# A change to a kernel

A Trainium2 kernel in raw Bass. Each change is traced through the code before it is run; then its result is given, and at the end why.

## The inputs

The reference program's inputs, by name, type and shape:

~~~text
x: float32 [32, 128, 128]
ctx_1024: float32 [32, 128, 128]
mask_BxS2_bf1: bool [32, 128]
mask_BxS_ik0: int32 [32, 128]
L0_xattn_Wq: float32 [128, 128]
L0_xattn_bq: float32 [128]
L0_xattn_Wk: float32 [128, 128]
L0_xattn_bk: float32 [128]
L0_xattn_Wv: float32 [128, 128]
L0_xattn_bv: float32 [128]
L0_xattn_Wo: float32 [128, 128]
L0_xattn_bo: float32 [128]
L0_ffn_w_gate: float32 [128, 8]
L0_ffn_w1: float32 [8, 128, 512]
L0_ffn_w2: float32 [8, 512, 128]
L1_xattn_Wq: float32 [128, 1024]
L1_xattn_Wkv: float32 [128, 2048]
L1_xattn_Wout: float32 [1024, 128]
L1_xattn_bout: float32 [128]
L1_ffn_w1: float32 [128, 512]
L1_ffn_b1: float32 [512]
L1_ffn_w2: float32 [512, 128]
L1_ffn_b2: float32 [128]
~~~

## The kernel

This version passes the check below. Parts that the changes do not touch are left out, as marked.

~~~python
import concourse.bass as bass
from concourse import mybir
from contextlib import ExitStack
FP32 = mybir.dt.float32
FP32R = mybir.dt.float32r
BF16 = mybir.dt.bfloat16
U8 = mybir.dt.uint8
U32 = mybir.dt.uint32
I32 = mybir.dt.int32
ALU = mybir.AluOpType
ACT = mybir.ActivationFunctionType
AXX = mybir.AxisListType.X
NB = 32
P = 128
NH = 16
G = 4
NU = NH // G
DH0 = P // NH
DH1 = 64
INNER = NH * DH1
PAIRS = INNER // P
NE = 8
HC = 4
REPS = 4
TILE = 2 * P
REGION = NB * P + TILE
MAX_TILES = 2 * NB * P // TILE + NE
EPS = 1e-5
FILL0 = 1e8
FILL1 = 1e6
def bf16_parts(value):
    import numpy as np
    parts, rest = [], np.float32(value)
    for _ in range(3):
        bits = np.array([rest], np.float32).view(np.uint32)
        part = ((bits + 0x7FFF + ((bits >> 16) & 1)) & 0xFFFF0000).astype(np.uint32).view(np.float32)[0]
        parts.append(float(part))
        rest = np.float32(rest - part)
    return parts
def over_steps(engine, step, first, last, ahead, behind=2, between=None, every=3):
    loop_start = (behind + 1) // 2
    loop_end = (NB - 1 - ahead) // 2
    for n in range(first, 2 * loop_start):
        step(n, n % 2)
    cuts = list(range(loop_start, loop_end, every)) + [loop_end] if between else [loop_start, loop_end]
    for k, (low, high) in enumerate(zip(cuts, cuts[1:])):
        if between:
            between(k)
        with engine.Fori(low, high) as i:
            step(i * 2, 0)
            step(i * 2 + 1, 1)
    if between:
        between(len(cuts) - 1)
    for n in range(2 * loop_end, last + 1):
        step(n, n % 2)
def exists(m):
    return not isinstance(m, int) or 0 <= m < NB
def loads(m, p):
    return 8 * (m - p) + 16
def is_sequence(k, m):
    return isinstance(m, int) and m == k
def upto(m, each=1, item=0):
    count = each * m + item + 1
    return min(count, each * NB) if isinstance(m, int) else count
def is_first(n):
    return isinstance(n, int) and n == -1
def wait(engine, semaphore, value):
    if isinstance(value, int) and value <= 0:
        return
    engine.wait_ge(semaphore, value)
def build(nc, x, ctx_in, mask_keys, mask_queries, wq0, bq0, wk0, bk0, wv0, bv0, wo0, bo0,
          gate_w, moe_w1, moe_w2, wq1, wkv1, wout1, bout1, ffn_w1, ffn_b1, ffn_w2, ffn_b2, out, c_dram, xs, ys):
    ctx = ExitStack()
    with ctx:
        def sb(name, shape, dt=FP32):
            return ctx.enter_context(nc.sbuf_tensor(name, shape, dt))
        def sem(name):
            return ctx.enter_context(nc.semaphore(name))
        v_dram = nc.dram_tensor("second_layer_values", (NB, P, INNER), FP32, kind="Internal").ap()
        ctx.enter_context(nc.allow_non_contiguous_dma(reason="small bias and weight layouts"))
        bank = [ctx.enter_context(nc.psum_tensor(f"bank{i}", [P, 512], FP32)) for i in range(8)]
        S_BANK, T_BANK = bank[0:2], bank[2:4]
        Y_BANK = (bank[4], bank[5], bank[6], bank[4])
        M_BANK, M2_BANK = bank[7], bank[5]
        O_BANK = bank[4][:, 3 * P:4 * P]
        FILL_BANK = bank[6]
        ident = sb("ident", [P, P])
        ones3 = sb("ones3", [P, P], BF16)
        one1 = sb("one1", [1, 1])
        ones_row = sb("ones_row", [P, 512], BF16)
        expo = sb("expo", [P, 1])
        iota_e = sb("iota_e", [P, NE])
        iota_t = sb("iota_t", [P, NB - 1])
        region = sb("region", [P, NE])
        upper = sb("upper", [P, P], BF16)
        onesb = sb("onesb", [P, P], BF16)
        zero = sb("zero", [P, P])
        X = sb("X", [P, NB, P])
# ... lines 99 to 106 left out
        brow_b = sb("brow_b", [1, 4, 3, P], BF16)
        brow = sb("brow", [P, 4, P], BF16)
        mk_bc = sb("mk_bc", [P, NB * P], U8)
        mk3 = sb("mk3", [3, NB * P], U8)
        mk_rows = sb("mk_rows", [P, NB * P], BF16)
        mq_i = sb("mq_i", [NB, P], I32)
        mq_f = sb("mq_f", [NB, 3, P])
        mq_b = sb("mq_b", [NB, 3, P], BF16)
        c_rows = sb("c_rows", [P, 2, P], BF16)
        YT = sb("YT", [P, 2, NH, P])
        VZ = YT[:, :, 0:PAIRS, :].rearrange("p a k (m w) -> p a (k m) w", w=DH1)
        KT1, QT1 = YT[:, :, 0:PAIRS, :], YT[:, :, PAIRS:, :]
        wqk1 = sb("wqk1", [P, 2, INNER])
        wv1 = sb("wv1", [P, INNER])
        wout = sb("wout", [P, PAIRS, P])
# ... lines 122 to 131 left out
        XN = sb("XN", [P, 2, P])
        CX = sb("CX", [P, 2, P])
        XCT = sb("XCT", [P, 2, 2, P])
        QF = sb("QF", [P, 2, NU, P])
        HF = sb("HF", [P, 2, NU, P])
        QS = sb("QS", [P, 2, NU, P], FP32R)
        QC, KC, PARTS = QF[:, 0, 0, :], QF[:, 1, 0, :], HF[:, 0, :, :]
        KBD = sb("KBD", [P, 2, NU, G, P], FP32R)
        wide = sb("wide", [P, 2 * 2 * PAIRS, P])
        XK = wide[:, 0:2, :]
        V_OUT = wide[:, PAIRS:2 * PAIRS, :].rearrange("p k s -> p (k s)")
        V1 = wide[:, 0:2 * PAIRS, :].rearrange("p (a k) s -> p a (k s)", a=2).rearrange("p a (h d) -> p a h d", h=NH)
        OT = wide[:, 2 * PAIRS:, :].rearrange("p (a k) s -> p a k s", a=2)
        OT0 = sb("OT0", [P, 2, P])
        RTS = sb("RTS", [P, P])
        RB = sb("RB", [P, P])
        nmx = sb("nmx", [P, 2, NH])
        den = sb("den", [P, 2, NH])
        rden = sb("rden", [P, 2, NH])
        PR = sb("PR", [P, NU, G * P])
        PTC = w1[:, 0:NU, :]
        PT0 = [YT[:, g // 2, PAIRS + 4 * (g % 2):PAIRS + 4 * (g % 2) + 4, :].rearrange("p j s -> p (j s)") for g in range(NU)]
        XND = sb("XND", [P, P])
        XDT = sb("XDT", [P, P])
        H = sb("H", [P, 2, HC, P])
# ... lines 157 to 178 left out
        XL, XT, YB = (PR[:, k, 0:TILE].rearrange("p (h s) -> p h s", h=2) for k in range(3))
        gidx = sb("gidx", [P, 2, 2], U32)
        GY = QF[:, 0, :, :].rearrange("p (a i) s -> p a i s", a=2)
        acc = QF[:, 1, 0:2, :]
        ld_bias, ld_mask, ld_w0, ld_w1, ld_ffn = (sem(s) for s in ("ld_bias", "ld_mask", "ld_w0", "ld_w1", "ld_ffn"))
        ld_bqk, ld_gate, ld_x0, ld_x1, ld_x2, ld_x3, ld_mk, ld_w2, ld_mq = (
            sem(s) for s in ("ld_bqk", "ld_gate", "ld_x0", "ld_x1", "ld_x2", "ld_x3", "ld_mk", "ld_w2", "ld_mq"))
        const_ready, pool_self, dve_self = (sem(s) for s in ("const_ready", "pool_self", "dve_self"))
        set_pe, set_copy, rows_moved, bd_zeroed = (sem(s) for s in ("set_pe", "set_copy", "rows_moved", "bd_zeroed"))
        rows_zeroed = sem("rows_zeroed")
        c_ready, c_stored = (sem(s) for s in ("c_ready", "c_stored"))
        wq_scaled, ld_kv = sem("wq_scaled"), sem("ld_kv")
        wo_strips = sem("wo_strips")
        parts_ready, out_stored = sem("parts_ready"), [sem("out_stored0"), sem("out_stored1")]
        def wait_apart(engine, *counts):
            counts = [(s, v if isinstance(v, int) else engine.to_reg(v)) for s, v in counts]
            engine.wait_ge(const_ready, 1)
            for s, v in counts:
                wait(engine, s, v)
        def names(prefix, words):
            return {w: sem(f"{prefix}_{w}") for w in words.split()}
        common = "stat var veps rstd xn ctx0 ctx1 tr xct "
        a = names("a", common + "kq v0 qc qh ql kc kh kl kw qw vc qs bd s mx e rd rb t pt0 pt1 pv rt rts oN o x pj pjv vst")
        c = names("c", common + "mask0 mask1 v0 v1 y yc s mx e rd nm t pt0 pt1 pv oT o x")
        rt = names("rt", "stat var veps rstd xn kept tr xct lg lgc top8 topi tope hot chosen cnt place next picked slots "
                         "placed sc0 sc1 zeroed zero0 counts tiles final gap egap")
        b = names("b", "xl tr xt h0 h1 hr0 hr1 y0 y1 yc0 yc1 st")
        mix = names("mix", "idx g0 g1 first done")
        d = names("d", "stat var veps rstd xn tr xct h hr y x")
        block = ctx.enter_context(nc.Block())
        x_v = x.rearrange("b s d -> s b d")
        flat_mask = mask_keys.rearrange("b s -> (b s)")
        def norm_dve_stats(dve, s, prev_x, m, p):
            if prev_x is not None:
                wait(dve, prev_x, m + 1)
            nc.vector.bn_stats(stats[:, p, :], X[:, m, :]).then_inc(s["stat"], 1)
            wait_apart(dve, (s["stat"], m + 1), (s["rstd"], m - 1))
            nc.vector.bn_aggr(mv[:, p, :], stats[:, p, :]).then_inc(s["var"], 1)
        def norm_pool(pool, s, m, p):
            p = 2 if s is d or s is rt else p
            wait_apart(pool, (s["var"], m + 1))
            nc.gpsimd.tensor_scalar(veps[:, p, :], mv[:, p, 1:2], EPS, None, ALU.add).then_inc(s["veps"], 1)
            wait(pool, s["veps"], m + 1)
            wait(pool, s["xn"], m if s is d or s is rt else m - 1)
            nc.gpsimd.tensor_tensor(rstd[:, p, :], veps[:, p, :], expo[:], ALU.pow).then_inc(s["rstd"], 1)
        def norm_dve_apply(dve, s, m, p):
            wait(dve, s["rstd"], m + 1)
            wait(dve, s["tr"], m - 1)
            nc.vector.tensor_scalar(XN[:, p, :], X[:, m, :], mv[:, p, 0:1], rstd[:, p, :],
                                    ALU.subtract, ALU.mult).then_inc(s["xn"], 1)
        def norm_alone_stats(dve, s, prev, m):
            wait_apart(dve, (prev, m + 1))
            nc.vector.bn_stats(stats[:, 2, :], X[:, bass.ds(m, 1), :].rearrange("p o d -> p (o d)")).then_inc(s["stat"], 1)
            wait_apart(dve, (s["stat"], m + 1), (s["rstd"], m))
            nc.vector.bn_aggr(mv[:, 2, :], stats[:, 2, :]).then_inc(s["var"], 1)
        def norm_alone_apply(dve, s, m):
            wait(dve, s["rstd"], m + 1)
            wait(dve, s["tr"], m)
            if s is rt:
                wait(dve, s["kept"], m)
            nc.vector.tensor_scalar(XND[:], X[:, bass.ds(m, 1), :].rearrange("p o d -> p (o d)"), mv[:, 2, 0:1],
                                    rstd[:, 2, :], ALU.subtract, ALU.mult).then_inc(s["xn"], 1)
        def load_ctx(sp, s, m, p):
            wait(sp, s["tr"], m - 1)
            sp.dma_start(CX[:, p, :], ctx_in[m]).then_inc(s[f"ctx{p}"], 16)
        def zero_last_tile(engine, e):
            fill = engine.value_load(fill_row[0:1, e:e + 1], min_val=e * REGION, max_val=e * REGION + NB * P)
            engine.dma_start(xs[bass.ds(fill, TILE), :].rearrange("(k p) d -> p k d", p=P),
                             zero[:].unsqueeze(1).broadcast_to([P, 2, P])).then_inc(rt["zero0" if e == 0 else "zeroed"], 16)
        def scale_pool(pool, s, m, p, g):
            wait(pool, s["rd"], NU * m + g + 1)
            unit = PR[:, g, :].rearrange("p (j k) -> p j k", j=G)
            nc.gpsimd.tensor_tensor(unit, unit, rden[:, p, G * g:G * g + G].unsqueeze(2).broadcast_to([P, G, P]),
                                    ALU.mult).then_inc(s["nm"], 1)
        def diagonal(p):
            first = VZ[:, p, 0:1, 0:DH0]
            return bass.AP(first.tensor, first.offset, [first.ap[0], [2 * DH1 + DH0, PAIRS], [DH1, 2], [1, DH0]])
        def spread(m_parity, operand):
            base = 2 * 4 * P * m_parity + 4 * P * operand
            return ys[base:base + 4 * P, :]
        @block.sync
        def _(sp):
# ... lines 261 to 285 left out
            def late_loads(k):
                piece[0] = k
                if k == 0:
                    sp.dma_start(X[:, 26:, :], x_v[:, 26:, :]).then_inc(ld_x3, 16)
                if k == 2:
                    sp.dma_start(ys[2 * NB * P:, :].rearrange("(k p) d -> p k d", p=P),
                                 zero[:].unsqueeze(1).broadcast_to([P, 2 * NE, P])).then_inc(rt["zeroed"], 16)
                    sp.dma_start(fb1[:], ffn_b1.rearrange("(c p) -> p c", p=P)).then_inc(ld_ffn, 16)
# ... lines 294 to 312 left out
            def step0(n, p):
                q = 1 - p
                if exists(n + 3):
                    load_ctx(sp, a, n + 3, q)
                if isinstance(n, int):
                    early_loads(n)
                if exists(n + 1):
                    if isinstance(n, int) and n + 1 < 2:
                        sp.wait_ge(bd_zeroed, n + 2)
                    wait_apart(sp, (a["kw"], 16 * (n + 2)), (a["s"], NU * (n)))
                    for j in range(G):
                        rows = spread(q, 1).rearrange("(g j x) s -> j x g s", g=NU, j=G)[j]
                        sp.dma_start(KBD[32 * j:32 * j + 32, q, :, j, :].bitcast(FP32), rows).then_inc(a["bd"], 16)
                    wait_apart(sp, (a["qw"], 32 * (n + 2)), (a["s"], NU * (n)))
                    sp.dma_start(QS[:, q, :, :].bitcast(FP32),
                                 spread(q, 0).rearrange("(g x) s -> x g s", g=NU)).then_inc(a["qs"], 16)
                if exists(n + 2):
                    wait_apart(sp, (a["kl"], n + 3), (a["bd"], 16 * G * (n + 1)))
                    sp.dma_start(spread(p, 1).rearrange("(c o i) s -> c o i s", o=2, i=2),
                                 PARTS[:, 0:2, :].unsqueeze(1).broadcast_to([P, 2, 2, P])).then_inc(a["kw"], 16)
                if exists(n + 1):
                    wait_apart(sp, (a["pjv"], 2 * (n + 2)))
                    sp.dma_start(v_dram[n + 1], V_OUT).then_inc(a["vst"], 16)
                if exists(n + 2):
                    wait_apart(sp, (a["ql"], n + 3), (a["qs"], 16 * (n + 1)))
                    for o in range(2):
                        sp.dma_start(spread(p, 0).rearrange("(c o i) s -> o c i s", o=2, i=2)[o],
                                     PARTS[:, 2 + o, :].unsqueeze(1).broadcast_to([P, 2, P])).then_inc(a["qw"], 16)
                if not isinstance(n, int):
                    load_piece(n)
                if isinstance(n, int) and n == -2:
                    sp.wait_ge(rows_zeroed, 1)
                    sp.wait_ge(parts_ready, 1)
                    for r in range(3):
                        sp.dma_start(brow[r:r + 1, :, :], brow_b[0:1, :, r, :]).then_inc(rows_moved, 16)
            over_steps(sp, step0, -3, NB + 3, 3, 4, late_loads, 2)
            sp.wait_ge(c_ready, 1)
            sp.dma_start(c_dram, mq_b[:]).then_inc(c_stored, 16)
            sp.wait_ge(c_stored, 16)
            sp.wait_ge(rows_zeroed, 5)
            sp.wait_ge(rows_zeroed, 3)
            sp.wait_ge(rt["counts"], 1)
            zero_last_tile(sp, 0)
            sp.wait_ge(rt["tiles"], 1)
            first = sp.value_load(tile_start[0:1, 0:1], min_val=0, max_val=MAX_TILES)
            for e in range(NE):
# ... lines 359 to 366 left out
                with sp.Fori(first, last) as t:
                    row = nc.s_assert_within(t * TILE + shift, e * REGION, e * REGION + NB * P)
                    wait_apart(sp, (b["tr"], t))
                    sp.dma_start(XL, xs[bass.ds(row, TILE), :].rearrange("(p h) d -> p h d", h=2)).then_inc(b["xl"], 16)
                first = last
            total = first
# ... lines 373 to 376 left out
            def step1(n, p):
                if exists(n + 2):
                    load_ctx(sp, c, n + 2, p)
                if exists(n):
                    wait(sp, c["pv"], NU * (n - 1))
                    sp.dma_start(V1[:, p, :, :].rearrange("p h d -> p (h d)"), v_dram[n]).then_inc(c[f"v{p}"], 16)
                if exists(n + 1):
                    wait(sp, c["s"], NU * n)
                    for half in range(2):
                        sp.dma_start(c_rows[DH1 * half:DH1 * half + 3, 1 - p, :], c_dram[n + 1]).then_inc(c[f"mask{1 - p}"], 16)
                if exists(n - 2):
                    wait(sp, d["x"], n - 1)
                    sp.dma_start(out[n - 2], acc[:, p, :]).then_inc(out_stored[p], 16)
            over_steps(sp, step1, -2, NB + 1, 3)
            sp.wait_ge(out_stored[0], 8 * NB)
            sp.wait_ge(out_stored[1], 8 * NB)
        @block.gpsimd
        def _(pool):
            nc.gpsimd.memset(ident[:], 0.0).then_inc(pool_self, 1)
            nc.gpsimd.memset(patt[0:1, 3:], 0.0)
            for k in range(3):
# ... lines 398 to 403 left out
            nc.gpsimd.memset(ones3[:], 1.0)
            nc.gpsimd.memset(brow[:], 0.0).then_inc(rows_zeroed, 1)
            flat_kbd = KBD[:].rearrange("p a g j s -> p a (g j s)").bitcast(FP32)
            nc.gpsimd.memset(flat_kbd[:, 0, :], 0.0).then_inc(bd_zeroed, 1)
            def late_constants(n):
                if n == -3:
                    nc.gpsimd.memset(mk_rows[:].bitcast(FP32), 0.0).then_inc(rows_zeroed, 1)
                if n == -2:
                    nc.gpsimd.memset(flat_kbd[:, 1, :], 0.0).then_inc(bd_zeroed, 1)
                    nc.gpsimd.memset(zero[:], 0.0).then_inc(rows_zeroed, 1)
                    nc.gpsimd.iota(iota_e[:], [[1, NE]], base=0, channel_multiplier=0, allow_small_or_imprecise_dtypes=True)
                    nc.gpsimd.iota(iota_t[:], [[TILE, NB - 1]], base=TILE, channel_multiplier=0, allow_small_or_imprecise_dtypes=True)
                    nc.gpsimd.memset(onesb[:], 1.0)
                    nc.gpsimd.memset(upper[:], 1.0).then_inc(pool_self, 1)
                    nc.gpsimd.iota(next_row[:], [[REGION, NE]], base=0, channel_multiplier=0, allow_small_or_imprecise_dtypes=True)
                    nc.gpsimd.iota(region[:], [[REGION, NE]], base=0, channel_multiplier=0, allow_small_or_imprecise_dtypes=True)
                    pool.wait_ge(pool_self, 2)
                    nc.gpsimd.affine_select(out=upper[:], in_=upper[:], compare_op=ALU.is_gt, fill=0.0, base=0,
                                            pattern=[[1, P]], channel_multiplier=-1).then_inc(rows_zeroed, 1)
                if n == 1:
                    nc.gpsimd.memset(ones_row[:], 1.0)
                    nc.gpsimd.memset(c_rows[:], 0.0).then_inc(rows_zeroed, 1)
            def step0(n, p):
                q = 1 - p
                if exists(n - 1):
                    wait_apart(pool, (a["rd"], n), (a["rt"], n - 1))
                    nc.gpsimd.tensor_copy(RB[:].rearrange("p (t k d) -> p k t d", t=2, k=PAIRS),
                                          rden[:, q, :].rearrange("p (k t) -> p k t", k=PAIRS).unsqueeze(3)
                                          .broadcast_to([P, PAIRS, 2, DH0])).then_inc(a["rb"], 1)
                if exists(n - 2):
                    norm_pool(pool, rt, n - 2, p)
                if exists(n + 3):
                    norm_pool(pool, a, n + 3, q)
                if isinstance(n, int):
                    late_constants(n)
                if exists(n - 3):
                    wait_apart(pool, (rt["xn"], n - 2), *([(rt[f"sc{q}"], 2 * loads(n - 5, q))] if exists(n - 5) else []))
                    nc.gpsimd.tensor_copy(XK[:, q, :], XND[:]).then_inc(rt["kept"], 1)
                if exists(n - 4):
                    for k in range(2):
                        wait_apart(pool, (rt["placed"], n - 3), (rt["kept"], n - 3))
                        nc.gpsimd.indirect_dma_start(xs, bass.IndirectOffsetOnAxis(scat_idx[:, p, k:k + 1], 0), XK[:, p, :],
                                                     None).then_inc(rt[f"sc{p}"], 16)
# ... lines 447 to 455 left out
            def step1(n, p):
                if exists(n - 2):
                    norm_pool(pool, d, n - 2, p)
                if exists(n):
                    scale_pool(pool, c, n, p, 0)
                    scale_pool(pool, c, n, p, 1)
                if exists(n + 3):
                    g = n + 3
                    wait_apart(pool, (mix["done"], g - 1))
                    nc.gpsimd.tensor_copy(gidx[:, 1 - p, :].unsqueeze(2), slot[:, :, bass.ds(g, 1)]).then_inc(mix["idx"], 1)
                    wait_apart(pool, (mix["idx"], g + 1))
                    for i in range(2):
                        nc.gpsimd.indirect_dma_start(GY[:, 1 - p, i, :], None, ys,
                                                     bass.IndirectOffsetOnAxis(gidx[:, 1 - p, i:i + 1], 0)).then_inc(mix[f"g{1 - p}"], 16)
                if exists(n):
                    scale_pool(pool, c, n, p, 2)
                    scale_pool(pool, c, n, p, 3)
                if exists(n + 2):
                    norm_pool(pool, c, n + 2, p)
            over_steps(pool, step1, -3, NB + 1, 3)
        @block.scalar
        def _(act):
            for i, src in enumerate((bv0, bo0, bout1, ffn_b2)):
                act.dma_start(brow_f[0:1, i, 0, :], src.unsqueeze(0)).then_inc(ld_bias, 16)
            act.dma_start(X[:, 2:8, :], x_v[:, 2:8, :]).then_inc(ld_x1, 16)
            def read_xct(s, m, p, both, free_sem, free_count):
                M_BANK = M2_BANK if s is a else bank[7]
                act.wait_ge(s["tr"], m + 1)
                wait(act, free_sem, free_count)
                k = 2 if both else 1
                nc.scalar.activation(XCT[:, p, 0:k, :], M_BANK[:, 0:k * P].rearrange("p (k s) -> p k s", k=k),
                                     ACT.Copy).then_inc(s["xct"], 1)
            def exponentials(s, m, p, g):
                wait_apart(act, (s["mx"], NU * m + g + 1), (s["t"], NU * (m - 1) + g + 1))
                for j in range(G):
                    h = G * g + j
                    last = nc.scalar.activation(PR[:, g, j * P:(j + 1) * P], S_BANK[g % 2][:, j * P:(j + 1) * P], ACT.Exp,
                                                bias=nmx[:, p, h:h + 1], accum_out=den[:, p, h:h + 1])
                last.then_inc(s["e"], 1)
            def read_PT(s, m, g):
                act.wait_ge(s["t"], NU * m + g + 1)
                wait(act, s["pv"], NU * (m - 1) + g + 1)
                nc.scalar.activation(PTC[:, g, :] if s is c else PT0[g], T_BANK[g % 2][:], ACT.Copy).then_inc(s["pt1"], 1)
            def read_v_half(m, half):
                act.wait_ge(a["pj"], 2 * m + half + 1)
                if half == 0:
                    wait_apart(act, (a["vst"], 16 * m))
                nc.scalar.activation(V_OUT[:, 512 * half:512 * half + 512], bank[6][:], ACT.Copy).then_inc(a["pjv"], 1)
            def step0(n, p):
                q = 1 - p
                if exists(n + 2):
                    read_xct(a, n + 2, p, True, a["v0"], n + 1)
                if exists(n):
                    exponentials(a, n, p, 0)
                if exists(n + 1):
                    read_v_half(n + 1, 0)
                if exists(n):
                    exponentials(a, n, p, 1)
                if exists(n - 1):
                    read_PT(a, n - 1, 3)
                if exists(n + 1):
                    read_v_half(n + 1, 1)
                if exists(n - 1):
                    act.wait_ge(a["rt"], n)
                    wait(act, a["oN"], n - 1)
                    nc.scalar.activation(RTS[:], M2_BANK[:, 2 * P:3 * P], ACT.Copy).then_inc(a["rts"], 1)
                if exists(n):
                    exponentials(a, n, p, 2)
                if exists(n + 2):
                    act.wait_ge(a["qc"], n + 3)
                    wait(act, a["qw"], 32 * (n + 2))
                    nc.scalar.activation(PARTS[:, 2, :].bitcast(FP32R), QC, ACT.Copy).then_inc(a["qh"], 1)
                if exists(n):
                    exponentials(a, n, p, 3)
                    read_PT(a, n, 1)
                if exists(n + 1):
                    act.wait_ge(a["v0"], n + 2)
                    wait(act, a["pv"], NU * (n))
                    nc.scalar.activation(diagonal(q), bank[4][:, 2 * P:3 * P].rearrange("p (k t d) -> p k t d", k=PAIRS, t=2),
                                         ACT.Copy).then_inc(a["vc"], 1)
            over_steps(act, step0, -3, NB + 3, 3, 4)
            act.wait_ge(ld_w1, 12 * 16)
            nc.scalar.activation(wqk1[:, 0, :], wqk1[:, 0, :], ACT.Copy, scale=float(DH1) ** -0.5).then_inc(wq_scaled, 1)
            act.wait_ge(rt["gap"], 1)
            nc.scalar.activation(egap[:], gap[:], ACT.Exp).then_inc(rt["egap"], 1)
            act.wait_ge(rows_zeroed, 3)
            act.wait_ge(rt["counts"], 1)
            for e in range(1, NE):
                zero_last_tile(act, e)
            act.wait_ge(rt["tiles"], 1)
            total = act.value_load(tile_start[0:1, NE:NE + 1], min_val=NE, max_val=MAX_TILES)
            with act.Fori(0, total) as t:
                for k in range(2):
                    act.wait_ge(b[f"h{k}"], t + 1)
                    act.wait_ge(b[f"y{k}"], t)
                    nc.scalar.activation(H[:, k, :, :].rearrange("p c s -> p (c s)"), bank[k][:], ACT.Relu).then_inc(b[f"hr{k}"], 1)
            def step1(n, p):
                q, m = 1 - p, n + 1
                def read_heads(half):
                    act.wait_ge(c["pv"], NU * (n - 1) + 2 * half + 2)
                    wait(act, c["o"], n - 2)
                    nc.scalar.activation(OT[:, q, 4 * half:4 * half + 4, :].rearrange("p c s -> p (c s)"), bank[5 + half][:],
                                         ACT.Copy).then_inc(c["oT"], 1)
                if exists(m):
                    read_xct(c, m, q, True, c["y"], NU * (m - 1))
                if exists(n):
                    exponentials(c, n, p, 0)
                    exponentials(c, n, p, 1)
                if exists(n - 1):
                    read_PT(c, n - 1, 3)
                if exists(n):
                    exponentials(c, n, p, 2)
                if exists(n - 1):
                    read_heads(0)
                    read_heads(1)
                if exists(n):
                    exponentials(c, n, p, 3)
                    read_PT(c, n, 1)
            over_steps(act, step1, -2, NB + 1, 3)
        @block.vector
        def _(dve):
            chain = [0]
            def link(ins):
                chain[0] += 1
                ins.then_inc(dve_self, 1)
                dve.wait_ge(dve_self, chain[0])
            nc.vector.memset(VZ[:, 0], 0.0)
            def bias_rows():
                dve.wait_ge(ld_w2, 32)
                nc.vector.tensor_copy(XND[:].rearrange("p (t k d) -> p t k d", t=2, k=PAIRS),
                                      nat0[:, 3, :].rearrange("p (k t d) -> p t k d", k=PAIRS, t=2)).then_inc(wo_strips, 1)
                dve.wait_ge(ld_bias, 64)
                link(nc.vector.tensor_copy(brow_b[:, :, 0, :], brow_f[:, 0:4, 0, :]))
                link(nc.vector.tensor_tensor(brow_f[:, 0:4, 1, :], brow_f[:, 0:4, 0, :], brow_b[:, :, 0, :], ALU.subtract))
                link(nc.vector.tensor_copy(brow_b[:, :, 1, :], brow_f[:, 0:4, 1, :]))
                nc.vector.tensor_tensor(brow_b[:, :, 2, :], brow_f[:, 0:4, 1, :], brow_b[:, :, 1, :],
                                        ALU.subtract).then_inc(parts_ready, 1)
            def late_inputs(k):
                if k == 1:
                    dve.wait_ge(ld_x3, 48)
            def weights_and_masks(n):
# ... lines 597 to 604 left out
                if n == -1:
# ... lines 606 to 608 left out
                    link(nc.vector.tensor_copy(pcol[:], bank[2][:, 2 * P:2 * P + 1]))
                    dve.wait_ge(rows_zeroed, 2)
                    nc.vector.tensor_scalar(mk_rows[0:3, 0:4 * P], mk3[:, 0:4 * P], -1.0, pcol[0:3, 0:1],
                                            ALU.add, ALU.mult).then_inc(set_copy, 1)
                    dve.wait_ge(ld_x1, 16)
                if n == 0:
                    link(nc.vector.memset(VZ[:, 1], 0.0))
                if n == 1:
                    nc.vector.tensor_scalar(mk_rows[0:3, 4 * P:], mk3[:, 4 * P:], -1.0, pcol[0:3, 0:1],
                                            ALU.add, ALU.mult).then_inc(set_copy, 1)
                if n == 2:
                    dve.wait_ge(ld_mk, 16)
                    dve.wait_ge(rows_zeroed, 4)
                if n == 3:
                    dve.wait_ge(ld_x2, 32)
                    dve.wait_ge(ld_mq, 16)
                    link(nc.vector.tensor_scalar(mq_f[:, 0, :], mq_i[:], -1.0, 1.0, ALU.mult, ALU.add))
                    link(nc.vector.tensor_scalar(mq_f[:, 1, :], mq_f[:, 0, :], -FILL1, None, ALU.mult))
                    link(nc.vector.tensor_copy(mq_b[:, 0, :], mq_f[:, 1, :]))
                    link(nc.vector.tensor_tensor(mq_f[:, 2, :], mq_f[:, 1, :], mq_b[:, 0, :], ALU.subtract))
                    link(nc.vector.tensor_copy(mq_b[:, 1, :], mq_f[:, 2, :]))
                    nc.vector.tensor_tensor(mq_b[:, 2, :], mq_f[:, 2, :], mq_b[:, 1, :], ALU.subtract).then_inc(c_ready, 1)
            def row_max(s, m, p, g):
                dve.wait_ge(s["s"], NU * m + g + 1)
                nc.vector.tensor_reduce(nmx[:, p, G * g:G * g + G], S_BANK[g % 2][:].rearrange("p (j k) -> p j k", j=G),
                                        AXX, ALU.max, negate=True).then_inc(s["mx"], 1)
            def sums_reciprocal(s, m, p, g):
                dve.wait_ge(s["e"], NU * m + g + 1)
                nc.vector.reciprocal(rden[:, p, G * g:G * g + G], den[:, p, G * g:G * g + G]).then_inc(s["rd"], 1)
            def read_PT(s, m, g):
                dve.wait_ge(s["t"], NU * m + g + 1)
                wait(dve, s["pv"], NU * (m - 1) + g + 1)
                nc.vector.tensor_copy(PTC[:, g, :] if s is c else PT0[g], T_BANK[g % 2][:]).then_inc(s["pt0"], 1)
            def step0(n, p):
                q = 1 - p
# ... lines 644 to 648 left out
                if exists(n + 1):
                    dve.wait_ge(a["qh"], n + 2)
                    wait(dve, a["qw"], 32 * (n + 1))
                    nc.vector.tensor_tensor(PARTS[:, 3, :].bitcast(FP32R), QC, PARTS[:, 2, :], ALU.subtract).then_inc(a["ql"], 1)
                if exists(n - 3):
                    dve.wait_ge(rt["tr"], n - 2)
# ... lines 655 to 778 left out
                def read_y(g):
                    dve.wait_ge(c["y"], NU * m + g + 1)
                    wait(dve, c["s"], NU * (m - 1))
                    nc.vector.tensor_copy(YT[:, q, G * g:G * g + G, :].rearrange("p h s -> p (h s)"),
                                          Y_BANK[g][:]).then_inc(c["yc"], 1)
                def add_experts(i, done):
                    xrow = X[:, bass.ds(n + 2, 1), :].rearrange("p o d -> p (o d)")
                    nc.vector.scalar_tensor_tensor(xrow, GY[:, p, i, :], gate[:, i, bass.ds(n + 2, 1)], xrow,
                                                   ALU.mult, ALU.add).then_inc(mix[done], 1)
# ... lines 788 to 847 left out
        def _(pe):
# ... lines 849 to 869 left out
            def transpose_in(s, m, p, both, m_free=None, m_count=0):
                M_BANK = M2_BANK if s is a else bank[7]
                pe.wait_ge(s["xn"], m + 1)
                if both:
                    pe.wait_ge(s[f"ctx{p}"], loads(m, p))
                if m_free is not None:
                    wait(pe, m_free, m_count)
                last = nc.tensor.transpose(M_BANK[:, 0:P], XN[:, p, :], ident[:])
                if both:
                    last = nc.tensor.transpose(M_BANK[:, P:2 * P], CX[:, p, :], ident[:])
                last.then_inc(s["tr"], 1)
            def transpose_unit(s, m, g):
                wait(pe, s["e"] if s is a else s["nm"], NU * m + g + 1)
                wait(pe, s[f"pt{g % 2}"], 2 * m + g // 2)
                for j in range(G):
                    last = nc.tensor.transpose(T_BANK[g % 2][:, j * P:(j + 1) * P], PR[:, g, j * P:(j + 1) * P], ident[:])
                last.then_inc(s["t"], 1)
            def step0(n, p):
# ... lines 888 to 890 left out
                def scores(m, p, g):
                    waits = [(a["e"], NU * m + g - 1)]
                    if g == 0:
                        waits += [(a["qs"], 16 * (m + 1)), (a["bd"], 16 * G * (m + 1))]
                    wait_apart(pe, *waits)
                    mm(S_BANK[g % 2][:].rearrange("p (j k) -> p j k", j=G), ones3[:],
                       mk_rows[:, bass.ds(m * P, P)].unsqueeze(1).broadcast_to([P, G, P]), start=True, stop=False,
                       skip_group_check=True)
                    mm(S_BANK[g % 2][:], QS[:, p, g, :], KBD[:, p, g, :, :].rearrange("p j s -> p (j s)"),
                       start=False, stop=True, skip_group_check=True).then_inc(a["s"], 1)
                def values(m, p):
                    for h in range(NH):
                        g, j = h // G, h % G
                        last = mm(O_BANK[DH1 * (j % 2):DH1 * (j % 2) + DH1, :], VZ[:, p, h, :], PT0[g][:, j * P:(j + 1) * P],
                                  start=(h < 2), stop=(h >= NH - 2))
                        if j == G - 1:
                            last.then_inc(a["pv"], 1)
# ... lines 908 to 988 left out
                if exists(n - 3):
                    pe.wait_ge(rt["xct"], n - 2)
                    wait(pe, rt["next"], upto(n - 4))
                    if isinstance(n, int):
                        wait(pe, rt["xct"], upto(n - 3))
                        wait(pe, rt["lgc"], upto(n - 4))
                    mm(M_BANK[:, 0:NE], XDT[:], gw[:], start=True, stop=True).then_inc(rt["lg"], 1)
                if exists(n):
                    scores(n, p, 2)
                if exists(n + 1):
                    pe.wait_ge(a["xct"], n + 2)
                    wait(pe, a["pjv"], upto(n + 1, 2, 0))
                    if isinstance(n, int):
                        wait(pe, a["pjv"], upto(n, 2, 1))
                    mm(FILL_BANK[:], XCT[:, q, 1, :], wv1[:, 512:1024], start=True, stop=True).then_inc(a["pj"], 1)
                if exists(n):
                    transpose_unit(a, n, 0)
                    scores(n, p, 3)
            over_steps(pe, step0, -3, NB + 3, 3, 4)
            pe.wait_ge(ld_ffn, 25 * 16)
            def transpose_tile(t):
                pe.wait_ge(b["xl"], t * 16 + 16)
                for k in range(2):
                    last = nc.tensor.transpose(bank[2][:, k * P:(k + 1) * P], XL[:, k, :], ident[:])
                last.then_inc(b["tr"], 1)
            pe.wait_ge(rt["tiles"], 1)
            starts = [pe.value_load(tile_start[0:1, e:e + 1], min_val=0, max_val=MAX_TILES) for e in range(NE + 1)]
            transpose_tile(0)
            for e in range(NE):
                with pe.Fori(starts[e], starts[e + 1]) as t:
                    pe.wait_ge(b["xt"], t + 1)
                    for k in range(2):
                        pe.wait_ge(b[f"hr{k}"], t)
                        for i in range(HC):
                            last = mm(bank[k][:, i * P:(i + 1) * P], w1[:, e, i * P:(i + 1) * P], XT[:, k, :], start=True, stop=True)
                        last.then_inc(b[f"h{k}"], 1)
                    transpose_tile(t + 1)
                    for k in range(2):
                        pe.wait_ge(b[f"hr{k}"], t + 1)
                        pe.wait_ge(b[f"yc{k}"], t)
                        for i in range(HC):
                            last = mm(bank[4 + k][:, 0:P], H[:, k, i, :], w2[:, e, i, :], start=(i == 0), stop=(i == HC - 1))
                        last.then_inc(b[f"y{k}"], 1)
            total = starts[NE]
            pe.wait_ge(wq_scaled, 1)
            pe.wait_ge(rows_zeroed, 5)
            def step1(n, p):
                q, m = 1 - p, n + 1
                def project_y(g):
                    if g == 0:
                        pe.wait_ge(c["xct"], m + 1)
                        wait(pe, d["x"], n - 2)
                    elif g == 3:
                        pe.wait_ge(c["yc"], NU * m + 1)
                    else:
                        wait(pe, c["oT"], 2 * m - 6 + g)
                    for j in range(G):
                        chunk = G * (g % 2) + j
                        last = mm(Y_BANK[g][:, j * P:(j + 1) * P], wqk1[:, 1 - g // 2, chunk * P:(chunk + 1) * P],
                                  XCT[:, q, 1 - g // 2, :], start=True, stop=True)
                    last.then_inc(c["y"], 1)
                def scores(m, p, pair):
                    wait(pe, c["yc"], NU * m + NU)
                    wait(pe, c["e"], NU * m + 2 * pair)
                    if pair == 0:
                        pe.wait_ge(c[f"mask{p}"], 2 * loads(m, p))
                    for j in range(G):
                        chunk = G * pair + j
                        for r in range(2):
                            half = slice(DH1 * r, DH1 * r + DH1)
                            mm(S_BANK[r][:, j * P:(j + 1) * P], QT1[half, p, chunk, :], KT1[half, p, chunk, :], start=(j == 0),
                               stop=False, skip_group_check=True)
                    for r in range(2):
                        half = slice(DH1 * r, DH1 * r + DH1)
                        mm(S_BANK[r][:], c_rows[half, p, :], ones_row[half, :], start=False, stop=True,
                           skip_group_check=True).then_inc(c["s"], 1)
                def values(m, p, pair):
                    if pair == 0:
                        wait(pe, c["pt0"], 2 * m + 2)
                        wait(pe, c["pt1"], 2 * m + 2)
                        pe.wait_ge(c[f"v{p}"], loads(m, p))
                        wait(pe, c["oT"], 2 * m)
                        if exists(n + 1):
                            pe.wait_ge(c["yc"], NU * (n + 1) + 3)
                    for j in range(G):
                        for r in range(2):
                            half = slice(DH1 * r, DH1 * r + DH1)
                            last = mm(bank[5 + pair][half, j * P:(j + 1) * P], V1[:, p, 2 * (G * pair + j) + r, :],
                                      PTC[:, 2 * pair + r, j * P:(j + 1) * P], start=True, stop=True)
                            if j == G - 1:
                                last.then_inc(c["pv"], 1)
                if exists(n):
                    scores(n, p, 0)
# ... lines 1082 to 1132 left out
_INS = ["x", "ctx_1024", "mask_BxS2_bf1", "mask_BxS_ik0", "L0_xattn_Wq", "L0_xattn_bq", "L0_xattn_Wk", "L0_xattn_bk",
        "L0_xattn_Wv", "L0_xattn_bv", "L0_xattn_Wo", "L0_xattn_bo", "L0_ffn_w_gate", "L0_ffn_w1", "L0_ffn_w2",
        "L1_xattn_Wq", "L1_xattn_Wkv", "L1_xattn_Wout", "L1_xattn_bout", "L1_ffn_w1", "L1_ffn_b1", "L1_ffn_w2", "L1_ffn_b2"]
def kernel(**inputs):
# ... lines 1137 to 1141 left out
    for name in _INS:
        a = _np.ascontiguousarray(inputs[name])
        arrays[f"in_{name}_dram"] = a
        args.append(nc.dram_tensor(f"in_{name}_dram", a.shape, mybir.dt.from_np(a.dtype), kind="ExternalInput").ap())
    args.append(nc.dram_tensor("out_0_dram", (NB, P, P), FP32, kind="ExternalOutput").ap())
    args.append(nc.dram_tensor("query_mask_parts", (NB, 3, P), BF16, kind="Internal").ap())
    for name, rows in (("expert_inputs", NE * REGION), ("expert_outputs", MAX_TILES * TILE)):
        args.append(nc.dram_tensor(name, (rows, P), FP32, kind="Internal").ap())
# ... lines 1150 to 1153 left out
~~~

## The check

Each version is built for the chip and then run in the instruction-level simulator with its race detector on. The run must end, and the outputs must be finite and agree with the reference within bounds. A version can fail by a data race, a semaphore race, a deadlock, NaN or inf, wrong values, a read of memory that it has not written, or a refusal by the build. The simulator fills memory that was never written with NaN and refuses most reads of bytes that still belong to an earlier tile.

## Change 1, to the kernel above

~~~diff
--- before.py
+++ after.py
@@ -87,7 +87,6 @@
         ident = sb("ident", [P, P])
         ones3 = sb("ones3", [P, P], BF16)
         one1 = sb("one1", [1, 1])
-        ones_row = sb("ones_row", [P, 512], BF16)
         expo = sb("expo", [P, 1])
         iota_e = sb("iota_e", [P, NE])
         iota_t = sb("iota_t", [P, NB - 1])
@@ -110,9 +109,8 @@
         mk3 = sb("mk3", [3, NB * P], U8)
         mk_rows = sb("mk_rows", [P, NB * P], BF16)
         mq_i = sb("mq_i", [NB, P], I32)
-        mq_f = sb("mq_f", [NB, 3, P])
-        mq_b = sb("mq_b", [NB, 3, P], BF16)
-        c_rows = sb("c_rows", [P, 2, P], BF16)
+        mq_f = sb("mq_f", [NB, 2, P])
+        fill_q = sb("fill_q", [P, NB])
         YT = sb("YT", [P, 2, NH, P])
         VZ = YT[:, :, 0:PAIRS, :].rearrange("p a k (m w) -> p a (k m) w", w=DH1)
         KT1, QT1 = YT[:, :, 0:PAIRS, :], YT[:, :, PAIRS:, :]
@@ -186,7 +184,7 @@
         const_ready, pool_self, dve_self = (sem(s) for s in ("const_ready", "pool_self", "dve_self"))
         set_pe, set_copy, rows_moved, bd_zeroed = (sem(s) for s in ("set_pe", "set_copy", "rows_moved", "bd_zeroed"))
         rows_zeroed = sem("rows_zeroed")
-        c_ready, c_stored = (sem(s) for s in ("c_ready", "c_stored"))
+        c_ready, c_turned, c_stored = (sem(s) for s in ("c_ready", "c_turned", "c_stored"))
         wq_scaled, ld_kv = sem("wq_scaled"), sem("ld_kv")
         wo_strips = sem("wo_strips")
         parts_ready, out_stored = sem("parts_ready"), [sem("out_stored0"), sem("out_stored1")]
@@ -199,7 +197,7 @@
             return {w: sem(f"{prefix}_{w}") for w in words.split()}
         common = "stat var veps rstd xn ctx0 ctx1 tr xct "
         a = names("a", common + "kq v0 qc qh ql kc kh kl kw qw vc qs bd s mx e rd rb t pt0 pt1 pv rt rts oN o x pj pjv vst")
-        c = names("c", common + "mask0 mask1 v0 v1 y yc s mx e rd nm t pt0 pt1 pv oT o x")
+        c = names("c", common + "sh v0 v1 y yc s mx e rd nm t pt0 pt1 pv oT o x")
         rt = names("rt", "stat var veps rstd xn kept tr xct lg lgc top8 topi tope hot chosen cnt place next picked slots "
                          "placed sc0 sc1 zeroed zero0 counts tiles final gap egap")
         b = names("b", "xl tr xt h0 h1 hr0 hr1 y0 y1 yc0 yc1 st")
@@ -346,10 +344,6 @@
                     for r in range(3):
                         sp.dma_start(brow[r:r + 1, :, :], brow_b[0:1, :, r, :]).then_inc(rows_moved, 16)
             over_steps(sp, step0, -3, NB + 3, 3, 4, late_loads, 2)
-            sp.wait_ge(c_ready, 1)
-            sp.dma_start(c_dram, mq_b[:]).then_inc(c_stored, 16)
-            sp.wait_ge(c_stored, 16)
-            sp.wait_ge(rows_zeroed, 5)
             sp.wait_ge(rows_zeroed, 3)
             sp.wait_ge(rt["counts"], 1)
             zero_last_tile(sp, 0)
@@ -380,10 +374,6 @@
                 if exists(n):
                     wait(sp, c["pv"], NU * (n - 1))
                     sp.dma_start(V1[:, p, :, :].rearrange("p h d -> p (h d)"), v_dram[n]).then_inc(c[f"v{p}"], 16)
-                if exists(n + 1):
-                    wait(sp, c["s"], NU * n)
-                    for half in range(2):
-                        sp.dma_start(c_rows[DH1 * half:DH1 * half + 3, 1 - p, :], c_dram[n + 1]).then_inc(c[f"mask{1 - p}"], 16)
                 if exists(n - 2):
                     wait(sp, d["x"], n - 1)
                     sp.dma_start(out[n - 2], acc[:, p, :]).then_inc(out_stored[p], 16)
@@ -420,9 +410,6 @@
                     pool.wait_ge(pool_self, 2)
                     nc.gpsimd.affine_select(out=upper[:], in_=upper[:], compare_op=ALU.is_gt, fill=0.0, base=0,
                                             pattern=[[1, P]], channel_multiplier=-1).then_inc(rows_zeroed, 1)
-                if n == 1:
-                    nc.gpsimd.memset(ones_row[:], 1.0)
-                    nc.gpsimd.memset(c_rows[:], 0.0).then_inc(rows_zeroed, 1)
             def step0(n, p):
                 q = 1 - p
                 if exists(n - 1):
@@ -486,12 +473,20 @@
                 nc.scalar.activation(XCT[:, p, 0:k, :], M_BANK[:, 0:k * P].rearrange("p (k s) -> p k s", k=k),
                                      ACT.Copy).then_inc(s["xct"], 1)
             def exponentials(s, m, p, g):
-                wait_apart(act, (s["mx"], NU * m + g + 1), (s["t"], NU * (m - 1) + g + 1))
+                if s is a:
+                    wait_apart(act, (s["mx"], NU * m + g + 1), (s["t"], NU * (m - 1) + g + 1))
+                else:
+                    act.wait_ge(s["mx"], NU * m + g + 1)
                 for j in range(G):
                     h = G * g + j
-                    last = nc.scalar.activation(PR[:, g, j * P:(j + 1) * P], S_BANK[g % 2][:, j * P:(j + 1) * P], ACT.Exp,
+                    scored = (S_BANK[g % 2] if s is a else PR[:, g, :])[:, j * P:(j + 1) * P]
+                    last = nc.scalar.activation(PR[:, g, j * P:(j + 1) * P], scored, ACT.Exp,
                                                 bias=nmx[:, p, h:h + 1], accum_out=den[:, p, h:h + 1])
                 last.then_inc(s["e"], 1)
+            def fill_rows(m, g):
+                wait_apart(act, (c["s"], NU * m + g + 1), (c["t"], NU * (m - 1) + g + 1))
+                nc.scalar.activation(PR[:, g, :], S_BANK[g % 2][:], ACT.Identity,
+                                     bias=fill_q[:, bass.ds(m, 1)]).then_inc(c["sh"], 1)
             def read_PT(s, m, g):
                 act.wait_ge(s["t"], NU * m + g + 1)
                 wait(act, s["pv"], NU * (m - 1) + g + 1)
@@ -536,6 +531,8 @@
             over_steps(act, step0, -3, NB + 3, 3, 4)
             act.wait_ge(ld_w1, 12 * 16)
             nc.scalar.activation(wqk1[:, 0, :], wqk1[:, 0, :], ACT.Copy, scale=float(DH1) ** -0.5).then_inc(wq_scaled, 1)
+            act.wait_ge(c_turned, 1)
+            nc.scalar.activation(fill_q[:], bank[7][:, P:P + NB], ACT.Copy).then_inc(c_stored, 1)
             act.wait_ge(rt["gap"], 1)
             nc.scalar.activation(egap[:], gap[:], ACT.Exp).then_inc(rt["egap"], 1)
             act.wait_ge(rows_zeroed, 3)
@@ -559,11 +556,15 @@
                 if exists(m):
                     read_xct(c, m, q, True, c["y"], NU * (m - 1))
                 if exists(n):
+                    fill_rows(n, 0)
+                    fill_rows(n, 1)
                     exponentials(c, n, p, 0)
                     exponentials(c, n, p, 1)
                 if exists(n - 1):
                     read_PT(c, n - 1, 3)
                 if exists(n):
+                    fill_rows(n, 2)
+                    fill_rows(n, 3)
                     exponentials(c, n, p, 2)
                 if exists(n - 1):
                     read_heads(0)
@@ -623,14 +624,11 @@
                     dve.wait_ge(ld_x2, 32)
                     dve.wait_ge(ld_mq, 16)
                     link(nc.vector.tensor_scalar(mq_f[:, 0, :], mq_i[:], -1.0, 1.0, ALU.mult, ALU.add))
-                    link(nc.vector.tensor_scalar(mq_f[:, 1, :], mq_f[:, 0, :], -FILL1, None, ALU.mult))
-                    link(nc.vector.tensor_copy(mq_b[:, 0, :], mq_f[:, 1, :]))
-                    link(nc.vector.tensor_tensor(mq_f[:, 2, :], mq_f[:, 1, :], mq_b[:, 0, :], ALU.subtract))
-                    link(nc.vector.tensor_copy(mq_b[:, 1, :], mq_f[:, 2, :]))
-                    nc.vector.tensor_tensor(mq_b[:, 2, :], mq_f[:, 2, :], mq_b[:, 1, :], ALU.subtract).then_inc(c_ready, 1)
+                    nc.vector.tensor_scalar(mq_f[:, 1, :], mq_f[:, 0, :], -FILL1, None, ALU.mult).then_inc(c_ready, 1)
             def row_max(s, m, p, g):
-                dve.wait_ge(s["s"], NU * m + g + 1)
-                nc.vector.tensor_reduce(nmx[:, p, G * g:G * g + G], S_BANK[g % 2][:].rearrange("p (j k) -> p j k", j=G),
+                dve.wait_ge(s["s"] if s is a else s["sh"], NU * m + g + 1)
+                scored = S_BANK[g % 2][:] if s is a else PR[:, g, :]
+                nc.vector.tensor_reduce(nmx[:, p, G * g:G * g + G], scored.rearrange("p (j k) -> p j k", j=G),
                                         AXX, ALU.max, negate=True).then_inc(s["mx"], 1)
             def sums_reciprocal(s, m, p, g):
                 dve.wait_ge(s["e"], NU * m + g + 1)
@@ -1005,6 +1003,8 @@
                     transpose_unit(a, n, 0)
                     scores(n, p, 3)
             over_steps(pe, step0, -3, NB + 3, 3, 4)
+            pe.wait_ge(c_ready, 1)
+            nc.tensor.transpose(bank[7][:, P:P + NB], mq_f[:, 1, :], ident[0:NB, 0:NB]).then_inc(c_turned, 1)
             pe.wait_ge(ld_ffn, 25 * 16)
             def transpose_tile(t):
                 pe.wait_ge(b["xl"], t * 16 + 16)
@@ -1031,7 +1031,8 @@
                         last.then_inc(b[f"y{k}"], 1)
             total = starts[NE]
             pe.wait_ge(wq_scaled, 1)
-            pe.wait_ge(rows_zeroed, 5)
+            pe.wait_ge(c_stored, 1)
+            pe.wait_ge(rows_zeroed, 4)
             def step1(n, p):
                 q, m = 1 - p, n + 1
                 def project_y(g):
@@ -1049,19 +1050,15 @@
                     last.then_inc(c["y"], 1)
                 def scores(m, p, pair):
                     wait(pe, c["yc"], NU * m + NU)
-                    wait(pe, c["e"], NU * m + 2 * pair)
-                    if pair == 0:
-                        pe.wait_ge(c[f"mask{p}"], 2 * loads(m, p))
+                    wait(pe, c["sh"], NU * m + 2 * pair)
                     for j in range(G):
                         chunk = G * pair + j
                         for r in range(2):
                             half = slice(DH1 * r, DH1 * r + DH1)
-                            mm(S_BANK[r][:, j * P:(j + 1) * P], QT1[half, p, chunk, :], KT1[half, p, chunk, :], start=(j == 0),
-                               stop=False, skip_group_check=True)
-                    for r in range(2):
-                        half = slice(DH1 * r, DH1 * r + DH1)
-                        mm(S_BANK[r][:], c_rows[half, p, :], ones_row[half, :], start=False, stop=True,
-                           skip_group_check=True).then_inc(c["s"], 1)
+                            last = mm(S_BANK[r][:, j * P:(j + 1) * P], QT1[half, p, chunk, :], KT1[half, p, chunk, :],
+                                      start=True, stop=True)
+                            if j == G - 1:
+                                last.then_inc(c["s"], 1)
                 def values(m, p, pair):
                     if pair == 0:
                         wait(pe, c["pt0"], 2 * m + 2)
~~~

### Trace

1. Hunks in order.
 - SBUF: `ones_row`, `mq_b` and `c_rows` go, `mq_f` shrinks to [NB, 2, P], and `fill_q` [P, NB] FP32 is new.
 - Semaphores: `c_turned` is new, `mask0 mask1` are dropped, and `sh` is added to `c`.
 - sync: the `c_dram` store, its waits and the per-step `c_rows` loads go.
 - gpsimd: the `ones_row` and `c_rows` memsets go, with one `rows_zeroed` increment.
 - scalar: `fill_rows` copies S_BANK plus bias into PR. `exponentials` for `c` works in place on PR. `fill_q` is copied from `bank[7][:, P:P + NB]`.
 - vector: the mask preparation ends at `mq_f[:, 1, :]`, and `row_max` for `c` reads PR after `sh`.
 - tensor: a transpose goes into bank 7 after the step0 loop. There are waits on `c_stored` 1 and `rows_zeroed` 4. Scores lose the mask matmul and wait on `sh`.

2. SBUF shrinks: 1024 + 512 + 768 + 512 bytes per partition leave and 128 arrive. Space is no concern.

3. `rows_zeroed`: the printed increments are brow, mk_rows, zero and upper, four in all. The PE wait of 4 is reachable, and DVE already waits for 4 at n == 2. No remaining printed wait asks for 5.

4. Mask values. `mq_f[:, 0, :]` is 1 - mask, and link orders it before the multiply by -FILL1. `c_ready` follows the multiply. The transpose takes [32, 128] with a [32, 32] identity and gives [128, 32]: queries on partitions, batches on columns. QT1 is the stationary operand in scores, so output partitions are queries and a per-partition bias fits. The Trainium skill's ScalarE page gives func(scale * in + bias) in fp32 with a [128,1] pointer bias, which gives the same fill as the three bf16 parts. `ACT.Identity` is an ordinary function there.

5. Is `fill_q` written before `fill_rows` reads it? ACT copies it and raises `c_stored`. PE waits for `c_stored` before step1, and `fill_rows(0,0)` waits for `c["s"]` 1, which only that later PE code raises. The same-engine read is therefore ordered through a semaphore.

6. PR in `c`. For m=0 the `t` waits are non-positive, so `s` alone guards. `s` comes after `yc`, `y`, `xct`, `tr` and `xn` of layer 1, which stand behind the expert phase through X and `mix["done"]`; the wait on expert stores is in lines left out. For m=5, g=2, `fill_rows` waits s >= 23 and t >= 19, so PR[:, 2] of m=4 has been transposed. Next `row_max` waits sh >= 23, and the in-place exp waits mx >= 23. Write, DVE read and rewrite are in a chain.

7. S_BANK. m=5, pair 0 waits sh >= 20; pair 1 waits sh >= 22. Only `fill_rows` reads these banks now, and that wait covers it. r=0 writes S_BANK[0] and r=1 S_BANK[1], so the two row tiles never share a bank. Each start=True clears bits over the bank, but each column block is a single matmul, and data is not cleared. The `s` increment sits on the j=3 matmul of each r, and matmuls complete in order by the TensorE page. m=31 ends at s = 128, sh = 128.

8. nmx, den and YT. nmx[:, p] of m=5 is rewritten after sh >= 21, hence after t >= 17, hence after e of m=4 began to be counted, beyond the exps of m=3. den follows the same chain. `read_y` still waits `c["s"]` for YT, and the last score matmul is what counts.

9. ACT order and deadlock. `fill_rows(n,0)` and `(n,1)` need t of (n-1, 0..1), already waited for by `read_PT(n-1,1)` in the prior step. `fill_rows(n,2)` and `(n,3)` stand behind `read_PT(n-1,3)`, which waits for all four. On the DVE, `row_max(n,2)` now depends on that `read_PT(n-1,3)`, hence on `sums_reciprocal(n-1,3)`; `row_max(n,0)` now depends on `read_xct(c, n+1)`, hence on `xn` of n+1. The DVE's step1 order is left out, so a cycle can be neither shown nor excluded. PE's wait on `sh` is met earlier than the old wait on `e`.

10. The new bank 7 write. The code is:
 `pe.wait_ge(c_ready, 1)`
 `nc.tensor.transpose(bank[7][:, P:P + NB], mq_f[:, 1, :], ident[0:NB, 0:NB])`
 c_ready is raised at DVE step n == 3, so at the end of the loop (n = 35) this wait holds nothing back. Who may still be reading bank 7? M_BANK is bank 7, and routing uses it: `mm(M_BANK[:, 0:NE], XDT[:], gw[:] ...)` raises `lg`.

11. Routing at the tail. That matmul for m = n-3 waits `wait(pe, rt["next"], upto(n - 4))` and, in the unrolled steps, `lgc` through n-4 and `xct`. These are guards for readers of the same bank, among them the logits copy and the counting that ends in `next`. At n=34 (m=31) the waits are next >= 31 and lgc >= 31, covering tokens up to m=30. At n=35 `exists(n - 3)` is exists(32), false, so this guard is not executed for m=31. The logits of m=31 are still to be read, and after them whatever count results `next` consumes. The PE's routing lines for m=31 in step 35 are left out; even if they wait for the logits copy, the result they produce is read by DVE after them, and no printed wait follows before the new transpose.

12. Could a neighbouring wait close it? `pe.wait_ge(ld_ffn, 25 * 16)` and `pe.wait_ge(rt["tiles"], 1)` both come after the transpose. `tiles` is what separated later bank 7 writes (layer 1 transposes) from the last routing reads before the change. The new write was placed in front of it. The columns P:P+32 may be disjoint from 0:NE, but the PSUM page says collisions go by bank and quadrant, not address. The transpose writes all 128 partitions, hence all quadrants.

13. The ACT copy has the same weakness: it waits only `c_turned`, so it can read bank 7 beside a DVE routing read. That page counts read against read as a collision too. In the other direction, layer 1 transposes into bank 7 are held by `c_stored`, which closes that side.

14. Weighing. The layer 1 score path holds through `s`, `sh`, `mx` and `t`, apart from the unseen DVE order of step 9. The bank 7 transpose is met earlier and no printed wait orders it after the last routing read for batch 31; `c_ready` is long past. Forecast: a PSUM bank conflict between PE (and then ACT) and DVE on bank 7 at the end of layer 0, with a hidden wait in the last step0 lines as the main way out, and a deadlock in step1 as the second risk.

Verdict before the run: it fails with a data race (chance of passing: 30 in 100).

### Result

The version failed with a data race.

~~~text
PsumBankConflict: PSUM bank conflict (core 0): DVE READ(bank7) and the earlier PE WRITE(bank7) both use PSUM bank 7, partitions 0-31, and nothing orders them: the earlier instruction is PE instruction #1766 and engine DVE is only synchronized with PE instructions through #1765.
Prior Instruction I-7320 :  PE Matmult wait:S[c_ready]>=1 out=[dt.float32@bank7_set+128:[[512, 128], [1, 32]]] in=[dt.float32@ident_set:[[128, 32], [1, 32]], dt.float32@mq_f_set+128:[[256, 32], [1, 128]]] start_tensor_calc=True stop_tensor_calc=True is_transpose=True tile_size=(32, 128) tile_position=(0, 0)  update:S[c_turned]++1
Current Instruction I-5302 : DVE TensorTensor wait:S[rt_cnt]>=32 out=[dt.float32@place_set:[[8, 128], [1, 8]]] in=[dt.float32@bank7_set:[[512, 128], [1, 8]], dt.float32@next_row_set:[[8, 128], [1, 8]]] op=AluOpType.add  update:S[rt_place]++1
~~~

## Trying a fix

Steps 11 and 12 found this: PE #1766 writes `bank7` columns 128 to 159, while the DVE read waiting `rt_cnt` 32 is batch 31's `place`. The transpose needs `place` and `next` at 32; waiting for `tiles` could close a cycle through ACT's `egap`.

~~~diff
--- before.py
+++ after.py
@@ -1005,4 +1005,6 @@
             over_steps(pe, step0, -3, NB + 3, 3, 4)
             pe.wait_ge(c_ready, 1)
+            pe.wait_ge(rt["place"], NB)
+            pe.wait_ge(rt["next"], NB)
             nc.tensor.transpose(bank[7][:, P:P + NB], mq_f[:, 1, :], ident[0:NB, 0:NB]).then_inc(c_turned, 1)
             pe.wait_ge(ld_ffn, 25 * 16)
~~~

`place` at 32 covers the read in the message; `next` at 32 likely covers the last count read. ACT reads only after `c_turned`, so it inherits both. The risk here is that the left-out code raises `next` fewer than 32 times, although the printed guards count one per batch. Layer 1's new order on DVE and ACT may still hide a deadlock, which is the larger doubt. Chance of passing: 77 in 100.

The patched version passed the check.

The run confirms that the two added waits order the transpose after batch 31's DVE read; it was not run on a chip. The patch cures the fault. `place` and `next` were not tested alone, so whether both are needed is open; that `next` covers the last read, and the `egap` cycle, were guesses at left-out lines, though the run shows that `next` reaches 32. PE gives up overlapping the transpose with the routing tail, and ACT's copy waits with it.

## Why change 1 failed

Before the change, PE passed `pe.wait_ge(rt["tiles"], 1)` before layer 1 wrote bank 7, which kept the routing tail apart from it; `c_ready`, raised at DVE step n == 3, could not. The rule is the Trainium skill's PSUM page: exclusion goes by bank and quadrant, whatever the columns. By that page an actual overlap on a chip raises `PSUM_COLLISION` and gives wrong data; not run there.

The trace in hindsight. Steps 10 to 12 decided it and hold.

Steps 9 and 11 rested partly on left-out lines. The failing run settles the doubt in step 11: no hidden wait ordered the pair. The deadlock doubt of step 9 is settled in the simulator, since the patched version keeps the same `fill_rows` order and ran to the end. The second conflict, in step 13, was not the pair reported. In the patched version ACT still reads bank 7, but its wait for `c_turned` now puts that read behind `place` and `next` at 32 as well.

To carry over. When a new access borrows a PSUM bank, find the reads and writes of that bank by other engines before and after it, the last iteration of a pipelined loop included, and check that waits order each of them against it, by bank and quadrant rather than by column.
